# A change to a kernel

A Trainium2 kernel in raw Bass. Each change is traced through the code before it is run; then its result is given, and at the end why.

## The inputs

From the reference program:

~~~python
kernel_name = 'mk_cond_seq_d2_seqx_r8_a44a9b'
~~~

The reference program's inputs, by name, type and shape:

~~~text
x: float32 [16, 128, 128]
cond_1024: float32 [16, 128]
mask_BxS_bk1: bool [16, 128]
L0_cond_norm1_w: float32 [128]
L0_cond_film1_w: float32 [128, 256]
L0_cond_film1_b: float32 [256]
L0_cond_q_w: float32 [128, 128]
L0_cond_q_b: float32 [128]
L0_cond_k_w: float32 [128, 128]
L0_cond_k_b: float32 [128]
L0_cond_v_w: float32 [128, 128]
L0_cond_v_b: float32 [128]
L0_cond_proj_w: float32 [128, 128]
L0_cond_proj_b: float32 [128]
L0_cond_norm2_w: float32 [128]
L0_cond_film2_w: float32 [128, 256]
L0_cond_film2_b: float32 [256]
L0_cond_mlp_w1: float32 [128, 512]
L0_cond_mlp_b1: float32 [512]
L0_cond_mlp_w2: float32 [512, 128]
L0_cond_mlp_b2: float32 [128]
L1_cond_qkv_w: float32 [384, 128]
L1_cond_qkv_b: float32 [384]
L1_cond_proj_w: float32 [128, 128]
L1_cond_proj_b: float32 [128]
L1_cond_fc1_w: float32 [512, 128]
L1_cond_fc1_b: float32 [512]
L1_cond_fc2_w: float32 [128, 512]
L1_cond_fc2_b: float32 [128]
L1_cond_ada_w: float32 [768, 128]
L1_cond_ada_b: float32 [768]
~~~

## The kernel

This version passes the check below. Parts that the changes do not touch are left out, as marked.

~~~python
from contextlib import ExitStack
import concourse.bass as bass
from concourse import mybir
F32 = mybir.dt.float32
F32R = mybir.dt.float32r
BF16 = mybir.dt.bfloat16
I32 = mybir.dt.int32
ALU = mybir.AluOpType
ACT = mybir.ActivationFunctionType
AX = mybir.AxisListType
B, N, C = 16, 128, 128
H, HD = 16, 8
F = 4 * C
FC = F // C
G = 4
# ... lines 16 to 18 left out
MROW = 12
# ... lines 20 to 33 left out
def build(nc, x, weights, rows, mask, mask_t, gates, out):
    with ExitStack() as ctx:
        def sb(name, shape, dt=F32):
            return ctx.enter_context(nc.sbuf_tensor(name, shape, dt))
        def sem(name):
            return ctx.enter_context(nc.semaphore(name))
        W = sb("W", [128, W_ALL])
        R = sb("R", [128, R_ALL])
        xs = sb("xs", [N, B, C])
        xb = sb("xb", [N, B, C])
# ... lines 44 to 52 left out
        ident = sb("ident", [128, 128])
        identb = sb("identb", [128, 128], BF16)
        xn = [sb(f"xn{u}", [N, G, C]) for u in range(2)]
# ... lines 56 to 65 stand in the diff
        arden = sb("arden", [N, 2, G])
        wvp = sb("wvp", [C, C])
# ... lines 68 to 76 left out
        gate = sb("gate", [N, B, 2, C])
        pbias1 = sb("pbias1", [N, C])
        bcol1 = sb("bcol1", [C, N])
        gtmp = sb("gtmp", [N, G, C])
        mask_i = sb("mask_i", [128, B, N], I32)
        maskt_i = sb("maskt_i", [N, B], I32)
        valid = sb("valid", [N, B])
        mod32 = sb("mod32", [128, 32])
        sel_f = sb("sel_f", [128, 4])
        row_amp = sb("row_amp", [128, 1])
# ... lines 87 to 93 stand in the diff
        qbv = [sb(f"qbv{u}", [N, C]) for u in range(2)]
        qk = [sb(f"qk{u}", [N, 2, H, HD]) for u in range(2)]
# ... lines 96 to 107 stand in the diff
        onT = [sb(f"onT{u}", [C, N]) for u in range(2)]
        attn = [sb(f"attn{u}", [N, C]) for u in range(2)]
        ps = ctx.enter_context(nc.psum_tensor("ps", [128, 8, 512], F32))
        def bank(i):
            return ps[:, i, :].rearrange("p (g n) -> p g n", g=G)
# ... lines 113 to 120 left out
        COL = {"q_b": 0, "k_b": 1, "v_b": 2, "n1": 3, "n2": 4, "film1": 5, "film2": 7, "mlp_b1": 9}
        COL1 = {"ada": 0, "v_b": 6, "fc1": 7}
# ... lines 123 to 132 stand in the diff
        PER_GROUP = 2 * G + 2
        def stats_end(k, g):
            return PER_GROUP * (G * k + g + 1)
        def settled(eng):
            eng.sem_inc(s["settled"], 1)
        def batch(t, b):
            return t[:, bass.ds(b, 1), :].rearrange("p a c -> p (a c)")
        block = ctx.enter_context(nc.Block())
        @block.sync
        def _(sp):
            sp.dma_start(xs[:, 0:G], x[:, 0:G]).then_inc(s["x_in0"], 16)
            for n, (a, b) in enumerate((("q", "x_end"), ("ada", "qkv"), ("mlp1", "m_end"), ("qkv", None))):
                a, b = W_AT[a], W_AT[b] if b else W_ALL
                sp.dma_start(W[:, a:b], weights[:, a:b]).then_inc(s[("w_attn0", "w_ada", "w_mlp0", "w_block1")[n]], 16)
                if n == 0:
                    for g in range(1, 4):
                        sp.dma_start(xs[:, G * g:G * g + G], x[:, G * g:G * g + G]).then_inc(s[f"x_in{g}"], 16)
# ... lines 150 to 152 left out
            sp.dma_start(gate[:], gates.rearrange("b f -> (b f)").partition_broadcast(128)).then_inc(s["gate_in"], 16)
            for g in range(4):
                sp.wait_ge(s["d_res"], g + 1)
                sp.dma_start(out[:, G * g:G * g + G], xs[:, G * g:G * g + G]).then_inc(s["y_out"], 16)
            sp.wait_ge(s["y_out"], 64)
        @block.tensor
        def _(pe):
            mm = nc.tensor.matmul
            def transposes(dst, src, signal):
                for j in range(G):
                    ins = nc.tensor.transpose(dst[:, j], src[:, j], ident[:])
# ... lines 164 to 167 left out
            def a_qkv(g):
# ... lines 169 to 173 left out
                for j in range(G):
                    ins = mm(bank(3)[:, j], hT[u][:, j], wvp[:], start=True, stop=True, skip_group_check=True)
                ins.then_inc(s["a_V"], 1)
            def a_scores(g):
# ... lines 178 to 180 left out
                for j in range(G):
                    ins = mm(bank(4 + 3 * u)[:, j], qT[u][:, j], kT[u][:, j], start=True, stop=True, skip_group_check=True)
# ... lines 183 to 187 left out
            def a_weighted(g):
# ... lines 189 to 191 left out
                for j in range(G):
                    ins = mm(bank(6)[:, j], pT0[g % 2][:, j], v0[g % 2][:, j], start=True, stop=True, skip_group_check=True)
                ins.then_inc(s["a_PV"], 1)
            def m_norm(p, g, t_bank):
                pe.wait_ge(s[p + "xn"], g + 1)
                if g:
                    pe.wait_ge(s[p + "h"], g)
                transposes(bank(t_bank), xn[g % 2], s[p + "T"])
            def m_up(p, g, w1, h_bank, chunks=range(FC)):
                for f in chunks:
# ... lines 202 to 205 left out
                    mm(ps[:, h_bank + f, :], w(w1, C, C * f), hT[g % 2][:], start=True, stop=True).then_inc(s[p + "M1"], 1)
            def m_down(p, g, w2, o_bank):
# ... lines 208 to 210 left out
                for j in range(G):
                    for f in range(FC):
                        ins = mm(bank(o_bank)[:, j], hid[g % 2][:, f, j], w(w2, C, C * f),
                                 start=(f == 0), stop=(f == FC - 1), skip_group_check=True)
                ins.then_inc(s[p + "M2"], 1)
            def front_a(b, u):
                pe.wait_ge(s["c_xc"], b + 1)
                nc.tensor.transpose(ps[:, 6, 0:N], xc[u][:], ident[:]).then_inc(s["c_Tx"], 1)
            def front_b(b, u):
                pe.wait_ge(s["c_h"], b + 1)
                mm(ps[:, 4, 0:2 * C], hc[u][:], w("qkv", 2 * C), start=True, stop=True).then_inc(s["c_QK"], 1)
                mm(ps[:, 7, 0:C], hc[u][:], w("qkv", C, 2 * C), start=True, stop=True).then_inc(s["c_V"], 1)
            def split_rows(u, n, t):
                return qkx[u][:, n].rearrange("n (t r) s d -> n t (r s d)", t=4)[:, t]
            def front_q(b, u):
                pe.wait_ge(s["c_lo"], 2 * b + 1)
                for t in range(4):
                    ins = nc.tensor.transpose(bank(6)[:, t], split_rows(u, 0, t), ident[:])
# ... lines 229 to 274 stand in the diff
                    pe.wait_ge(s["c_v"], b + 1)
                    if not isinstance(b, int) or b:
# ... lines 277 to 286 stand in the diff
                pe.wait_ge(s["c_oT"], b + 1)
                for e in range(2):
                    ins = nc.tensor.transpose(ps[:, 5, 128 * e:128 * e + 128], oT[u][:, e], ident[:])
                ins.then_inc(s["c_T2"], 1)
            def back_b(b, u):
                pe.wait_ge(s["c_on"], b + 1)
                nc.tensor.transpose(ps[:, 4, 0:N], on[u][:].rearrange("n h d -> n (h d)"), ident[:]).then_inc(s["c_T3"], 1)
# ... lines 294 to 324 stand in the diff
                ins = mm(ps[:, 7, B * j:B * j + B], w(("film1", "film2")[j // 2], C, C * (j % 2)), w("cond", B),
                         start=(j == 0), stop=True, skip_group_check=True)
            ins.then_inc(s["film_mm"], 1)
# ... lines 328 to 330 left out
            mm(ps[:, 6, 0:C], w("vt"), w("proj"), start=True, stop=True).then_inc(s["wvp_mm"], 1)
            pe.wait_ge(s["bcol_ok"], 1)
            mm(ps[:, 5, 0:C], bcol[:], w("proj"), start=True, stop=True).then_inc(s["wvp_mm"], 1)
# ... lines 334 to 349 left out
            m_norm("b_", 1, 0)
# ... lines 351 to 353 left out
            pe.wait_ge(s["w_ada"], 16)
            pe.wait_ge(s["silu_ok"], 1)
# ... lines 356 to 361 stand in the diff
                         skip_group_check=True)
            ins.then_inc(s["gate_mm"], 1)
# ... lines 364 to 367 left out
            mm(ps[:, 6, 0:C], bcol1[:], w("proj1"), start=True, stop=True).then_inc(s["bias_mm"], 1)
            m_norm("b_", 2, 0)
            m_down("b_", 0, "mlp2", 5)
            m_up("b_", 2, "mlp1", 1)
            m_norm("b_", 3, 0)
# ... lines 373 to 377 left out
            front_a(0, 0)
            pe.wait_ge(s["b_gelu"], 4 * FC)
            front_b(0, 0)
# ... lines 381 to 395 stand in the diff
            m_norm("d_", 1, 6)
            back_a(B - 1, 1)
            m_up("d_", 0, "fc1", 0, range(2))
            back_b(B - 1, 1)
            m_up("d_", 0, "fc1", 0, range(2, 4))
            back_c(B - 1, 1)
            m_up("d_", 1, "fc1", 0)
            m_norm("d_", 2, 6)
            m_down("d_", 0, "fc2", 7)
            m_up("d_", 2, "fc1", 0)
# ... lines 406 to 411 left out
        def _(act):
            a = nc.scalar.activation
            act.dma_start(W[:, 0:W_AT["q"]], weights[:, 0:W_AT["q"]]).then_inc(s["w_film"], 16)
            act.dma_start(R[:, :], rows.partition_broadcast(128)).then_inc(s["rows_in"], 16)
            act.dma_start(mask_i[:], mask.rearrange("b n -> (b n)").partition_broadcast(128)).then_inc(s["mask_in"], 16)
            act.dma_start(maskt_i[:], mask_t).then_inc(s["mask_in"], 16)
            act.wait_ge(s["w_film"], 16)
            a(cond_e[:], w("cond", B), ACT.Exp, scale=-1.0).then_inc(s["silu_e"], 1)
            def affine(p, g, k, src):
                act.wait_ge(s[p + "T"], g + 1)
                for j in range(G):
                    b = G * g + j
                    ins = a(hT[g % 2][:, j], src[:, j], ACT.Identity, bias=shift[:, k, b:b + 1],
# ... lines 425 to 463 left out
            def front_h(b, u):
                act.wait_ge(s["c_Tx"], b + 1)
                act.wait_ge(s["ada_ok"], 1)
                a(hc[u][:], ps[:, 6, 0:N], ACT.Identity, bias=shift[:, 2, bass.ds(b, 1)],
                  scale=scale[:, 2, bass.ds(b, 1)]).then_inc(s["c_h"], 1)
            def front_v(b, u):
                act.wait_ge(s["c_V"], b + 1)
                v = ps[:, 7, 0:C].rearrange("n (a k d) -> n a k d", k=2, d=HD)
                slots = vx[u][:].rearrange("n (a z) -> n a z", z=64)
                for k in range(2):
                    ins = a(slots[:, :, 48 * k:48 * k + HD], v[:, :, k], ACT.Copy)
                ins.then_inc(s["c_v"], 1)
            def front_hi(b, u):
                for n, (ready, slots, signal) in enumerate((("c_q", slice(0, 2), "c_hiq"), ("c_k", slice(0, 4, 2), "c_hik"))):
                    act.wait_ge(s[ready], b + 1)
                    a(qkx[u][:, n, :, slots].bitcast(F32R), qk[u][:, n].unsqueeze(2).broadcast_to((N, H, 2, HD)),
                      ACT.Copy).then_inc(s[signal], 1)
# ... lines 481 to 486 stand in the diff
                    a(pT[u][:, 2 * e:2 * e + 2], ps[:, 2 * e:2 * e + 2, :].rearrange("n r (t q) -> n r t q", t=4),
                      ACT.Exp, scale=HD ** -0.5).then_inc(s["c_exp"], 1)
# ... lines 489 to 517 stand in the diff
            gelus("d_", 0, ACT.Gelu_apprx_tanh, "cols1", COL1["fc1"], 0)
            gelus("d_", 1, ACT.Gelu_apprx_tanh, "cols1", COL1["fc1"], 0)
            affine("d_", 2, 3, bank(6))
            gelus("d_", 2, ACT.Gelu_apprx_tanh, "cols1", COL1["fc1"], 0)
            affine("d_", 3, 3, bank(6))
            gelus("d_", 3, ACT.Gelu_apprx_tanh, "cols1", COL1["fc1"], 0)
        @block.vector
        def _(dve):
            v = nc.vector
            v.memset(half[:], -0.5).then_inc(s["half_ok"], 1)
            def statistics(k, g):
                ok = s["stats_ok"]
                base = stats_end(k, g) - PER_GROUP
                if base:
                    dve.wait_ge(ok, base)
                for j in range(G):
                    v.bn_stats(bn[:, j], xs[:, G * g + j]).then_inc(ok, 1)
                for j in range(G):
                    dve.wait_ge(ok, base + j + 1)
                    v.bn_aggr(agg[:, j], bn[:, j]).then_inc(ok, 1)
                ve = var_eps[:, k, G * g:G * g + G]
                dve.wait_ge(ok, base + 2 * G)
                if k < 2:
                    v.tensor_tensor(mean_sq[:], agg[:, :, 0], agg[:, :, 0], ALU.mult).then_inc(ok, 1)
# ... lines 542 to 547 left out
            def m_norm(p, k, g):
                dve.wait_ge(s[p + "pow"], g + 1)
                if g > 1:
                    dve.wait_ge(s[p + "T"], g - 1)
                for j in range(G):
                    b = G * g + j
                    if k == 1:
                        ins = v.tensor_scalar(xn[g % 2][:, j], xs[:, b], rstd[:, 1, b:b + 1], None, ALU.mult)
                    else:
                        ins = v.tensor_scalar(xn[g % 2][:, j], xs[:, b], mean[:, 1, b:b + 1], rstd[:, 3, b:b + 1],
                                              ALU.subtract, ALU.mult)
                ins.then_inc(s[p + "xn"], 1)
# ... lines 560 to 626 left out
            def b_residual(g):
# ... lines 628 to 630 left out
                v.tensor_tensor(xs[:, b:b + G], bank(5), xb[:, b:b + G], ALU.add).then_inc(s["b_res"], 1)
                dve.wait_ge(s["b_res"], g + 1)
                statistics(2, g)
            def d_residual(g):
# ... lines 635 to 638 left out
                v.tensor_tensor(gmul[g % 2][:], bank(7), gate[:, b:b + G, 1, :], ALU.mult).then_inc(s["d_gm"], 1)
                dve.wait_ge(s["d_gm"], g + 1)
                dve.wait_ge(s["d_xb"], g + 1)
                v.tensor_tensor(xs[:, b:b + G], gmul[g % 2][:], xb[:, b:b + G], ALU.add).then_inc(s["d_res"], 1)
            dve.wait_ge(s["a_res"], 12)
            statistics(1, 2)
# ... lines 645 to 651 stand in the diff
                                      1.0 if n < 2 else 0.0, ALU.add, ALU.add)
            ins.then_inc(s["ada_ok"], 1)
            dve.wait_ge(s["gate_mm"], 1)
# ... lines 655 to 662 stand in the diff
            v.tensor_scalar(row_amp[:], mod32[:, MROW:MROW + 1], -MASKED, None, ALU.mult)
            v.tensor_scalar(row_neg[:], mod32[:, MROW:MROW + 1], MASKED, None, ALU.mult).then_inc(s["selc_ok"], 1)
            dve.wait_ge(s["bias_mm"], 1)
            v.tensor_tensor(pbias1[:], ps[:, 6, 0:C], row("proj1_b"), ALU.add).then_inc(s["pbias_ok"], 1)
            b_residual(0)
            m_norm("b_", 1, 3)
            b_residual(1)
            b_residual(2)
            def front_x(b, u):
                if not isinstance(b, int) or b >= 2:
                    dve.wait_ge(s["c_Tx"], b - 1)
                settled(dve)
                v.tensor_scalar(xc[u][:], batch(xs, b), mean[:, 0, bass.ds(b, 1)], rstd[:, 2, bass.ds(b, 1)],
                                ALU.subtract, ALU.mult).then_inc(s["c_xc"], 1)
            def front_qk(b, u):
                dve.wait_ge(s["c_QK"], b + 1)
                dve.wait_ge(s["c_qbv"], b + 1)
                settled(dve)
                v.scalar_tensor_tensor(out=qk[u][:, 0].rearrange("n h d -> n (h d)"), in0=ps[:, 4, 0:C],
                                       scalar=valid[:, bass.ds(b, 1)], in1=qbv[u][:], op0=ALU.mult, op1=ALU.add)\
                    .then_inc(s["c_q"], 1)
                v.tensor_tensor(qk[u][:, 1].rearrange("n h d -> n (h d)"), ps[:, 4, C:2 * C], row("qk_b", C, C), ALU.add)\
                    .then_inc(s["c_k"], 1)
# ... lines 686 to 699 stand in the diff
                dve.wait_ge(s["c_nm"], 4 * b + 1)
                settled(dve)
                v.scalar_tensor_tensor(out=rest, in0=m, scalar=valid[:, bass.ds(b, 1)], in1=nm[u][:, :, 0:4],
                                       op0=ALU.mult, op1=ALU.subtract).then_inc(s["c_nm"], 1)
                dve.wait_ge(s["c_nm"], 4 * b + 2)
                v.tensor_copy(nm[u][:, :, 4:8], rest).then_inc(s["c_nm"], 1)
                dve.wait_ge(s["c_nm"], 4 * b + 3)
# ... lines 707 to 713 stand in the diff
                v.reciprocal(rden[u][:], o[:, :, HD]).then_inc(s["c_rden"], 1)
                dve.wait_ge(s["c_rden"], b + 1)
                v.tensor_tensor(on[u][:], o[:, :, 0:HD], rden[u][:].unsqueeze(2).broadcast_to((N, 16, HD)), ALU.mult)\
                    .then_inc(s["c_on"], 1)
            def turned_o(b, u):
                dve.wait_ge(s["c_T3"], b + 1)
                v.tensor_copy(onT[u][:], ps[:, 4, 0:N]).then_inc(s["c_onT"], 1)
            def gated(b, u):
                dve.wait_ge(s["c_pr"], b + 1)
                dve.wait_ge(s["gate_in"], 16)
                settled(dve)
                v.tensor_tensor(attn[u][:], ps[:, 5, 0:C], gate[:, bass.ds(b, 1), 0, :].rearrange("p a c -> p (a c)"),
                                ALU.mult).then_inc(s["c_at"], 1)
            def next_statistics(b):
                dve.wait_ge(s["c_res"], b + 1)
                settled(dve)
                v.bn_stats(bn_c[:], batch(xs, b)).then_inc(s["c_st"], 1)
                dve.wait_ge(s["c_st"], 4 * b + 1)
                settled(dve)
                v.bn_aggr(agg_c[:], bn_c[:]).then_inc(s["c_st"], 1)
                dve.wait_ge(s["c_st"], 4 * b + 2)
# ... lines 735 to 774 stand in the diff
            m_norm("d_", 3, 2)
            next_statistics(B - 1)
            d_residual(0)
            m_norm("d_", 3, 3)
# ... lines 779 to 782 left out
        def _(pool):
            p = nc.gpsimd
            for m in (ident, identb):
                p.memset(m[:], 0.0).then_inc(s["ident_ok"], 1)
            pool.wait_ge(s["ident_ok"], 2)
# ... lines 788 to 793 stand in the diff
                else:
                    pool.wait_ge(s["c_st"], 4 * G * (g + 1))
# ... lines 796 to 798 left out
            def bias_add(g, bias, signal):
                b = G * g
                p.tensor_tensor(xb[:, b:b + G], xs[:, b:b + G], bias.unsqueeze(1).broadcast_to((N, G, C)), ALU.add)\
                    .then_inc(signal, 1)
            def a_norm(g):
# ... lines 804 to 807 left out
                for j in range(G):
                    b = G * g + j
                    ins = p.tensor_scalar(xn[g % 2][:, j], xs[:, b], rstd[:, 0, b:b + 1], 0.0, ALU.mult, ALU.add)
                ins.then_inc(s["a_xn"], 1)
# ... lines 812 to 814 left out
            p.tensor_scalar(bcol[:], ident[:], 0.0, col("cols0", COL["v_b"]), ALU.mult, ALU.add).then_inc(s["bcol_ok"], 1)
# ... lines 816 to 825 left out
            p.tensor_scalar(bcol1[:], ident[:], 0.0, col("cols1", COL1["v_b"]), ALU.mult, ALU.add).then_inc(s["bcol_ok"], 1)
# ... lines 827 to 830 left out
                pool.wait_ge(s["a_res"], G * (g + 1))
                bias_add(g, row("mlp_b2"), s["b_xb"])
# ... lines 833 to 863 stand in the diff
                    pool.wait_ge(s[signal], b + 1)
                    p.tensor_tensor(qkx[u][:, n, :, lo].bitcast(F32R), qk[u][:, n].unsqueeze(2).broadcast_to((N, H, 2, HD)),
                                    qkx[u][:, n, :, hi], ALU.subtract).then_inc(s["c_lo"], 1)
            def residual(b, u):
                pool.wait_ge(s["c_at"], b + 1)
# ... lines 869 to 897 stand in the diff
                                ALU.mult).then_inc(s["d_gp"], 1)
                pool.wait_ge(s["d_gp"], g + 1)
                p.tensor_tensor(xb[:, b:b + G], xs[:, b:b + G], gtmp[:], ALU.add).then_inc(s["d_xb"], 1)
                pool.wait_ge(s["d_xb"], g + 1)
# ... lines 902 to 908 stand in the diff
            root(3, 3, s["d_pow"])
            for g in range(1, 4):
                d_bias(g)
def kernel(**inputs):
    import numpy as np
    import concourse.bacc as bacc
    from concourse.bass_utils import run_bass_kernel_spmd
    a = {k: np.asarray(v) for k, v in inputs.items()}
    l0 = {k[8:]: v for k, v in a.items() if k.startswith("L0_cond_")}
    l1 = {k[8:]: v for k, v in a.items() if k.startswith("L1_cond_")}
# ... lines 919 to 926 stand in the diff
                         l0["film2_b"], l0["mlp_b1"]),
# ... lines 928 to 936 stand in the diff
    in_map = {
        "x": np.ascontiguousarray(a["x"].transpose(1, 0, 2)),
        "weights": np.ascontiguousarray(np.concatenate([packed[n] for n, size in _W if size], axis=1)),
        "rows": np.concatenate([l0["proj_b"], l0["mlp_b2"], l1["qkv_b"][:2 * C], l1["proj_b"], l1["fc2_b"],
                                ada_b[2], ada_b[5]]),
        "mask": a["mask_BxS_bk1"].astype(np.int32),
        "mask_t": np.ascontiguousarray(a["mask_BxS_bk1"].T).astype(np.int32),
# ... lines 944 to 951 left out
~~~

## The check

Each version is built for the chip and then run in the instruction-level simulator with its race detector on. The run must end, and the outputs must be finite and agree with the reference within bounds. A version can fail by a data race, a semaphore race, a deadlock, NaN or inf, wrong values, a read of memory that it has not written, or a refusal by the build. The simulator fills memory that was never written with NaN and refuses most reads of bytes that still belong to an earlier tile. The race detector takes semaphore waits and drains, with what follows from them, as order. Queue order serves between TensorE's matmuls and transposes, except in the row-tile case below; on another engine it does not order a compute instruction's write after an earlier compute instruction's read, whatever the distance. It also counts as data races, when nothing orders them, two engines on one PSUM bank and 32-partition quadrant, reads included; two matmuls from different row tiles of one tiling mode into one bank and quadrant; and two Pool instructions in which different Q7 cores both read or both write the same 16 partitions, the cores being counted from each operand's start partition. A wait on an engine's compute instruction covers its earlier compute instructions. Most reads of SBUF or PSUM bytes last written under another tensor's name are refused, padding included.

## Change 1, to the kernel above

~~~diff
--- before.py
+++ after.py
@@ -56,10 +56,8 @@
         hT = [sb(f"hT{u}", [C, G, N]) for u in range(2)]
         scale = sb("scale", [C, 4, B])
         shift = sb("shift", [C, 4, B])
-        qT = [sb(f"qT{u}", [C, G, N]) for u in range(2)]
-        kT = [sb(f"kT{u}", [C, G, N]) for u in range(2)]
-        v0 = [sb(f"av{u}", [N, G, C]) for u in range(2)]
-        p0 = [sb(f"ap{u}", [N, G, N]) for u in range(2)]
+        shared = sb("shared", [128, 8, G, N])
+        qT, kT, v0, p0 = ([shared[:, 2 * n + u] for u in range(2)] for n in range(4))
         pT0 = [sb(f"apT{u}", [N, G, N]) for u in range(2)]
         amax = sb("amax", [N, 2, G])
         aden = sb("aden", [N, 2, G])
@@ -87,7 +85,12 @@
         row_neg = sb("row_neg", [128, 1])
         mask_term = sb("mask_term", [128, B, N], BF16)
         sel_base = sb("sel_base", [128, 4, N], BF16)
-        pick_mask = sb("pick_mask", [128, N], BF16)
+        upto = sb("upto", [128, 128])
+        mask_b = sb("mask_b", [128, B, N], BF16)
+        first = sb("first", [N, B])
+        nofirst = [sb(f"nofirst{u}", [N, N]) for u in range(2)]
+        keep = [sb(f"keep{u}", [N, N]) for u in range(2)]
+        turn_k = [sb(f"turn_k{u}", [N, N], F32R) for u in range(2)]
         sel = [sb(f"sel{u}", [128, 4, N], BF16) for u in range(2)]
         xc = [sb(f"xc{u}", [N, C]) for u in range(2)]
         hc = [sb(f"hc{u}", [C, N]) for u in range(2)]
@@ -96,12 +99,14 @@
         qkx = [sb(f"qkx{u}", [N, 2, H, 4, HD]) for u in range(2)]
         qxT = [sb(f"qxT{u}", [128, 4, N], F32R) for u in range(2)]
         kxT = [sb(f"kxT{u}", [128, 4, N], F32R) for u in range(2)]
+        qdiag = [sb(f"qdiag{u}", [128, 4, 4, N], F32R) for u in range(2)]
+        kdiag = [sb(f"kdiag{u}", [128, 4, 4, N], F32R) for u in range(2)]
         vx = [sb(f"vx{u}", [N, 8 * 64]) for u in range(2)]
         nmax = [sb(f"nmax{u}", [N, 16]) for u in range(2)]
         mrest = [sb(f"mrest{u}", [N, 16]) for u in range(2)]
         nm = [sb(f"nm{u}", [N, 4, 32], BF16) for u in range(2)]
-        nmT = [sb(f"nmT{u}", [128, N], BF16) for u in range(2)]
-        pT = [sb(f"pT{u}", [N, 4, 4, N]) for u in range(2)]
+        nmdiag = [sb(f"nmdiag{u}", [128, 4, N], BF16) for u in range(2)]
+        pT = [shared[:, 4 * u:4 * u + 4] for u in range(2)]
         oT = [sb(f"oT{u}", [128, 2, N]) for u in range(2)]
         rden = [sb(f"rden{u}", [N, 16]) for u in range(2)]
         on = [sb(f"on{u}", [N, 16, HD]) for u in range(2)]
@@ -123,10 +128,10 @@
         names = """settled x_in0 x_in1 x_in2 x_in3 w_film w_attn0 w_ada w_mlp0 w_block1 rows_in mask_in gate_out gate_in y_out
             ident_ok half_ok stats_ok film_mm film_one film_ok silu_e silu_one silu_ok
             ada_mm ada_ok gate_mm gate_ok bias_mm wvp_mm wvp_ok bias_ok bcol_ok pbias_ok
-            valid_ok mod32_ok selc_ok mterm_ok selbase_ok pick_ok c_vinit
+            valid_ok mod32_ok selc_ok mterm_ok selbase_ok upto_ok maskb_ok diag_ok c_first c_keep c_turn c_vinit
             a_pow a_xn a_xb a_T a_h a_Q a_K a_V a_qT a_kT a_v a_S a_max a_exp a_PT a_pT a_PV a_rden a_res
             b_pow b_xn b_xb b_T b_h b_M1 b_gelu b_M2 b_res
-            c_pow c_xb c_gp c_nv c_sel c_qbv c_xc c_Tx c_h c_QK c_V c_q c_k c_v c_hiq c_hik c_lo c_Tq c_Tk c_qT c_kT
+            c_pow c_xb c_gp c_nv c_sel c_qbv c_xc c_Tx c_h c_QK c_V c_q c_k c_v c_hiq c_hik c_lo c_Tq c_Tk c_qT c_kT c_qd c_kd
             c_S c_max c_nm c_NT c_nmT c_ST c_exp c_PV c_oT c_T2 c_rden c_on c_T3 c_onT c_pr c_at c_res c_st
             d_pow d_xn d_xb d_T d_h d_M1 d_gelu d_M2 d_gm d_gp d_res""".split()
         s = {n: sem(n) for n in names}
@@ -229,46 +234,41 @@
                 ins.then_inc(s["c_Tq"], 1)
             def front_k(b, u):
                 pe.wait_ge(s["c_lo"], 2 * b + 2)
+                pe.wait_ge(s["c_turn"], b + 1)
                 pe.wait_ge(s["c_v"], b + 1)
                 for t in range(4):
-                    ins = nc.tensor.transpose(bank(7)[:, t], split_rows(u, 1, t), ident[:])
+                    ins = mm(bank(7)[:, t], split_rows(u, 1, t).bitcast(F32R), turn_k[u][:], start=True, stop=True,
+                             skip_group_check=True)
                 ins.then_inc(s["c_Tk"], 1)
-            def rows_of(r):
-                return slice(32 * r, 32 * r + 32)
-            def scores(b, u, e, first):
-                if e == 0:
-                    pe.wait_ge(s["c_sel"], b + 1)
-                if not first:
-                    pe.wait_ge(s["c_exp"], 2 * b + e - 1)
-                for r in (2 * e, 2 * e + 1):
-                    mm(ps[:, r, :], pick_mask[rows_of(r), :], sel[u][rows_of(r)], start=True, stop=False,
-                       skip_group_check=True)
-                if e == 0:
-                    pe.wait_ge(s["c_qT"], b + 1)
-                    pe.wait_ge(s["c_kT"], b + 1)
+            def scores(b, u, back):
+                pe.wait_ge(s["c_qT"], b + 1)
+                pe.wait_ge(s["c_kd"], b + 1)
                 for t in range(4):
-                    for r in (2 * e, 2 * e + 1):
-                        ins = mm(bank(r)[:, t], qxT[u][rows_of(r), t], kxT[u][rows_of(r), t], start=False, stop=True,
-                                 skip_group_check=True)
-                ins.then_inc(s["c_S"], 1)
-            def scores_t(b, u, e):
-                pe.wait_ge(s["c_max"], 2 * b + e + 1)
+                    if back and t % 2 == 0:
+                        pe.wait_ge(s["c_exp"], 2 * b + t // 2 - 1)
+                    ins = mm(ps[:, t, :], qxT[u][:, t], kdiag[u][:, t], start=True, stop=True)
+                    if t % 2:
+                        ins.then_inc(s["c_S"], 1)
+            def scores_t(b, u):
+                pe.wait_ge(s["c_kT"], b + 1)
+                pe.wait_ge(s["c_qd"], b + 1)
                 for t in range(4):
-                    for r in (2 * e, 2 * e + 1):
-                        mm(bank(r)[:, t], kxT[u][rows_of(r), t], qxT[u][rows_of(r), t], start=(t == 0), stop=False,
-                           skip_group_check=True)
-            def turn_maxima(b, u):
+                    if t % 2 == 0:
+                        pe.wait_ge(s["c_max"], 2 * b + t // 2 + 1)
+                    mm(ps[:, t, :], kxT[u][:, t], qdiag[u][:, t], start=True, stop=False, skip_group_check=True)
+            def turn_maxima(b, u, front):
+                if front:
+                    pe.wait_ge(s["c_k"], b + 2)
                 pe.wait_ge(s["c_nm"], 4 * b + 4)
-                nc.tensor.transpose(ps[:, 6, 0:N // 2].bitcast(BF16), nm[u][:].rearrange("n r k -> n (r k)"),
+                nc.tensor.transpose(ps[:, 4, 256:256 + N // 2].bitcast(BF16), nm[u][:].rearrange("n r k -> n (r k)"),
                                     identb[:]).then_inc(s["c_NT"], 1)
-            def subtract_maxima(b, u, e):
-                if e == 0:
-                    pe.wait_ge(s["c_nmT"], b + 1)
+            def subtract_maxima(b, u):
+                pe.wait_ge(s["c_nmT"], b + 1)
+                pe.wait_ge(s["c_sel"], b + 1)
                 for t in range(4):
-                    for r in (2 * e, 2 * e + 1):
-                        ins = mm(bank(r)[:, t], sel[u][rows_of(r), t], nmT[u][rows_of(r), :], start=False, stop=True,
-                                 skip_group_check=True)
-                ins.then_inc(s["c_ST"], 1)
+                    ins = mm(ps[:, t, :], sel[u][:, t], nmdiag[u][:], start=False, stop=True, skip_group_check=True)
+                    if t % 2:
+                        ins.then_inc(s["c_ST"], 1)
             def weighted(b, u, e):
                 pe.wait_ge(s["c_exp"], 2 * b + e + 1)
                 if e == 0:
@@ -277,10 +277,11 @@
                         pe.wait_ge(s["c_at"], b)
                     else:
                         pe.wait_ge(s["b_res"], 4)
-                v = vx[u][:].rearrange("n (e t s c) -> n e t s c", e=2, t=4, s=2)
+                v = vx[u][:].rearrange("n (e j s c) -> n e j s c", e=2, j=4, s=2)
+                p = pT[u].rearrange("n (e t) (k s) q -> n e (t k) s q", e=2, k=2)
                 for s2 in range(2):
-                    for t in range(4):
-                        ins = mm(ps[32 * t:32 * t + 32, 5, N * e:N * e + N], v[:, e, t, s2], pT[u][:, 2 * e + s2, t],
+                    for j in range(4):
+                        ins = mm(ps[32 * j:32 * j + 32, 5, N * e:N * e + N], v[:, e, j, s2], p[:, e, j, s2],
                                  start=(s2 == 0), stop=(s2 == 1), skip_group_check=True)
                 ins.then_inc(s["c_PV"], 1)
             def back_a(b, u):
@@ -294,31 +295,28 @@
             def back_c(b, u):
                 pe.wait_ge(s["c_onT"], b + 1)
                 mm(ps[:, 5, 0:C], onT[u][:], w("proj1"), start=True, stop=True).then_inc(s["c_pr"], 1)
-            def step(b, u, first=False, last=False):
-                scores(b, u, 0, first)
-                scores(b, u, 1, first)
-                if not last:
-                    front_a(b + 1, 1 - u)
-                if not first:
+            def step(b, u, back=True, front=True, ahead=True):
+                scores(b, u, back)
+                if front:
+                    front_b(b + 1, 1 - u)
+                if back:
                     weighted(b - 1, 1 - u, 0)
                     weighted(b - 1, 1 - u, 1)
-                if not last:
-                    front_b(b + 1, 1 - u)
-                scores_t(b, u, 0)
-                turn_maxima(b, u)
-                scores_t(b, u, 1)
-                subtract_maxima(b, u, 0)
-                subtract_maxima(b, u, 1)
-                if not first:
+                scores_t(b, u)
+                if back:
                     back_a(b - 1, 1 - u)
-                if not last:
+                if front:
                     front_q(b + 1, 1 - u)
-                    pe.wait_ge(s["c_k"], b + 2)
-                if not first:
+                turn_maxima(b, u, front)
+                subtract_maxima(b, u)
+                if back:
                     back_b(b - 1, 1 - u)
-                if not last:
+                if front:
                     front_k(b + 1, 1 - u)
-                if not first:
+                if ahead:
+                    pe.wait_ge(s["c_qT"], b + 2)
+                    front_a(b + 2, u)
+                if back:
                     back_c(b - 1, 1 - u)
             pe.wait_ge(s["w_film"], 16)
             for j in range(4):
@@ -356,6 +354,9 @@
             for n, j in enumerate((1, 4, 0, 3)):
                 ins = mm(ps[:, 6, B * n:B * n + B], w("ada", C, C * j), silu[:], start=(n == 0), stop=True,
                          skip_group_check=True)
+            pe.wait_ge(s["upto_ok"], 2)
+            pe.wait_ge(s["valid_ok"], 1)
+            ins = mm(ps[:, 6, 4 * B:5 * B], upto[:], valid[:], start=False, stop=True, skip_group_check=True)
             ins.then_inc(s["ada_mm"], 1)
             for n, j in enumerate((2, 5)):
                 ins = mm(ps[0:B, 7, C * n:C * n + C], silu[:], w("ada", C, C * j), start=(n == 0), stop=True,
@@ -381,15 +382,16 @@
             m_down("b_", 3, "mlp2", 5)
             front_q(0, 0)
             front_k(0, 0)
-            pe.wait_ge(s["pick_ok"], 1)
-            pe.wait_ge(s["c_vinit"], 8)
-            step(0, 0, first=True)
+            pe.wait_ge(s["c_qT"], 1)
+            front_a(1, 1)
+            pe.wait_ge(s["c_vinit"], 10)
+            step(0, 0, back=False)
             step(1, 1)
             with pe.Fori(0, B // 2 - 2) as i:
                 step(2 * i + 2, 0)
                 step(2 * i + 3, 1)
-            step(B - 2, 0)
-            step(B - 1, 1, last=True)
+            step(B - 2, 0, ahead=False)
+            step(B - 1, 1, front=False, ahead=False)
             m_norm("d_", 0, 6)
             weighted(B - 1, 1, 0)
             weighted(B - 1, 1, 1)
@@ -481,6 +483,12 @@
             def front_q(b, u):
                 act.wait_ge(s["c_Tq"], b + 1)
                 a(qxT[u][:], bank(6), ACT.Copy).then_inc(s["c_qT"], 1)
+            def front_qdiag(b, u):
+                act.wait_ge(s["c_qT"], b + 1)
+                for r in range(4):
+                    rows = slice(32 * r, 32 * r + 32)
+                    ins = a(qdiag[u][rows, :, r], qxT[u][rows], ACT.Copy)
+                ins.then_inc(s["c_qd"], 1)
             def weights_of(b, u):
                 for e in range(2):
                     act.wait_ge(s["c_ST"], 2 * b + e + 1)
@@ -489,29 +497,34 @@
             def back_o(b, u):
                 act.wait_ge(s["c_PV"], 2 * b + 2)
                 a(oT[u][:], ps[:, 5, 0:2 * N].rearrange("p (e n) -> p e n", e=2), ACT.Copy).then_inc(s["c_oT"], 1)
-            def step(b, u, first=False, last=False):
-                if not last:
-                    front_h(b + 1, 1 - u)
-                if not first:
-                    back_o(b - 1, 1 - u)
-                if not last:
+            def step(b, u, back=True, front=True, ahead=True):
+                if front:
                     front_v(b + 1, 1 - u)
                     front_hi(b + 1, 1 - u)
+                if back:
+                    back_o(b - 1, 1 - u)
+                if front:
+                    front_q(b + 1, 1 - u)
                 weights_of(b, u)
-                if not last:
-                    front_q(b + 1, 1 - u)
+                if front:
+                    front_qdiag(b + 1, 1 - u)
+                if ahead:
+                    front_h(b + 2, u)
             front_h(0, 0)
-            act.wait_ge(s["c_vinit"], 4)
+            act.wait_ge(s["c_vinit"], 6)
             front_v(0, 0)
             front_hi(0, 0)
             front_q(0, 0)
-            step(0, 0, first=True)
+            act.wait_ge(s["diag_ok"], 4)
+            front_qdiag(0, 0)
+            front_h(1, 1)
+            step(0, 0, back=False)
             step(1, 1)
             with act.Fori(0, B // 2 - 2) as i:
                 step(2 * i + 2, 0)
                 step(2 * i + 3, 1)
-            step(B - 2, 0)
-            step(B - 1, 1, last=True)
+            step(B - 2, 0, ahead=False)
+            step(B - 1, 1, front=False, ahead=False)
             affine("d_", 0, 3, bank(6))
             back_o(B - 1, 1)
             affine("d_", 1, 3, bank(6))
@@ -645,7 +658,12 @@
             m_norm("b_", 1, 2)
             dve.wait_ge(s["a_res"], 16)
             statistics(1, 3)
+            dve.wait_ge(s["mask_in"], 32)
+            v.tensor_copy(valid[:], maskt_i[:]).then_inc(s["valid_ok"], 1)
+            dve.wait_ge(s["valid_ok"], 1)
             dve.wait_ge(s["ada_mm"], 1)
+            v.scalar_tensor_tensor(out=first[:], in0=ps[:, 6, 4 * B:5 * B], scalar=1.0, in1=valid[:], op0=ALU.is_equal,
+                                   op1=ALU.mult)
             for n, j in enumerate((1, 4, 0, 3)):
                 dst = scale[:, 2 + n, :] if n < 2 else shift[:, n, :]
                 ins = v.tensor_scalar(dst, ps[:, 6, B * n:B * n + B], col("cols1", COL1["ada"] + j),
@@ -655,8 +673,6 @@
             v.tensor_tensor(gate_rows[:].rearrange("b g c -> b (g c)"), ps[0:B, 7, 0:2 * C], row("gate_b", 2 * C)[0:B, :],
                             ALU.add).then_inc(s["gate_ok"], 1)
             dve.wait_ge(s["ident_ok"], 4)
-            dve.wait_ge(s["mask_in"], 32)
-            v.tensor_copy(valid[:], maskt_i[:]).then_inc(s["valid_ok"], 1)
             v.tensor_reduce(mod32[:], ident[:].rearrange("p (r k) -> p k r", r=4), AX.X, ALU.add).then_inc(s["mod32_ok"], 1)
             dve.wait_ge(s["mod32_ok"], 1)
             v.tensor_reduce(sel_f[:], mod32[:, 0:12].rearrange("p (k t) -> p t k", t=4), AX.X, ALU.add)
@@ -686,14 +702,19 @@
             def front_k(b, u):
                 dve.wait_ge(s["c_Tk"], b + 1)
                 v.tensor_copy(kxT[u][:], bank(7)).then_inc(s["c_kT"], 1)
+                dve.wait_ge(s["c_kT"], b + 1)
+                for r in range(4):
+                    rows = slice(32 * r, 32 * r + 32)
+                    ins = v.tensor_copy(kdiag[u][rows, :, r], kxT[u][rows])
+                ins.then_inc(s["c_kd"], 1)
             def maxima(b, u, e):
                 dve.wait_ge(s["c_S"], 2 * b + e + 1)
                 v.tensor_reduce(nmax[u][:, 8 * e:8 * e + 8],
-                                ps[:, 2 * e:2 * e + 2, :].rearrange("n r (t k) -> n (r t) k", t=4), AX.X, ALU.max,
+                                ps[:, 2 * e:2 * e + 2, :].rearrange("n t (r k) -> n (t r) k", r=4), AX.X, ALU.max,
                                 negate=True).then_inc(s["c_max"], 1)
             def split_max(b, u):
-                m = nmax[u][:].rearrange("n (r t) -> n r t", r=4)
-                rest = mrest[u][:].rearrange("n (r t) -> n r t", r=4)
+                m = nmax[u][:].rearrange("n (t r) -> n r t", r=4)
+                rest = mrest[u][:].rearrange("n (t r) -> n r t", r=4)
                 dve.wait_ge(s["c_max"], 2 * b + 2)
                 settled(dve)
                 v.tensor_scalar(nm[u][:, :, 0:4], m, valid[:, bass.ds(b, 1)], None, ALU.mult).then_inc(s["c_nm"], 1)
@@ -707,7 +728,10 @@
                 v.tensor_tensor(nm[u][:, :, 8:12], rest, nm[u][:, :, 4:8], ALU.subtract).then_inc(s["c_nm"], 1)
             def turned_max(b, u):
                 dve.wait_ge(s["c_NT"], b + 1)
-                v.tensor_copy(nmT[u][:], ps[:, 6, 0:N // 2].bitcast(BF16)).then_inc(s["c_nmT"], 1)
+                for r in range(4):
+                    rows = slice(32 * r, 32 * r + 32)
+                    ins = v.tensor_copy(nmdiag[u][rows, r], ps[rows, 4, 256:256 + N // 2].bitcast(BF16))
+                ins.then_inc(s["c_nmT"], 1)
             def normalise(b, u):
                 o = ps[:, 5, 0:256].rearrange("n (h z) -> n h z", z=16)
                 dve.wait_ge(s["c_T2"], b + 1)
@@ -735,40 +759,43 @@
                 settled(dve)
                 v.tensor_copy(mean[:, 1, bass.ds(b, 1)], agg_c[:, 0:1]).then_inc(s["c_st"], 1)
                 v.tensor_scalar(var_eps[:, 3, bass.ds(b, 1)], agg_c[:, 1:2], EPS, None, ALU.add).then_inc(s["c_st"], 1)
-            def step(b, u, first=False, last=False, second=False):
-                if not last:
-                    front_x(b + 1, 1 - u)
+            def step(b, u, back=True, front=True, ahead=True, stats=True):
                 maxima(b, u, 0)
+                if front:
+                    front_qk(b + 1, 1 - u)
                 maxima(b, u, 1)
                 split_max(b, u)
-                if not last:
-                    front_qk(b + 1, 1 - u)
                 turned_max(b, u)
-                if not first and not second:
+                if back:
+                    normalise(b - 1, 1 - u)
+                if ahead:
+                    front_x(b + 2, u)
+                if back:
+                    turned_o(b - 1, 1 - u)
+                if front:
+                    front_k(b + 1, 1 - u)
+                if back:
+                    gated(b - 1, 1 - u)
+                if stats:
                     next_statistics(b - 2)
-                if not first:
-                    normalise(b - 1, 1 - u)
-                    turned_o(b - 1, 1 - u)
-                if not last:
-                    front_k(b + 1, 1 - u)
-                if not first:
-                    gated(b - 1, 1 - u)
             dve.wait_ge(s["c_pow"], 1)
             front_x(0, 0)
             front_qk(0, 0)
             b_residual(3)
+            dve.wait_ge(s["diag_ok"], 4)
             front_k(0, 0)
+            front_x(1, 1)
             dve.wait_ge(s["c_pow"], 4)
-            step(0, 0, first=True)
-            step(1, 1, second=True)
+            step(0, 0, back=False, stats=False)
+            step(1, 1, stats=False)
             with dve.Fori(0, B // 2 - 2) as i:
                 step(2 * i + 2, 0)
                 step(2 * i + 3, 1)
-            step(B - 2, 0)
-            step(B - 1, 1, last=True)
+            step(B - 2, 0, ahead=False)
+            step(B - 1, 1, front=False, ahead=False)
             m_norm("d_", 3, 0)
+            m_norm("d_", 3, 1)
             next_statistics(B - 2)
-            m_norm("d_", 3, 1)
             normalise(B - 1, 1)
             turned_o(B - 1, 1)
             gated(B - 1, 1)
@@ -788,6 +815,10 @@
             for m in (ident, identb):
                 p.affine_select(out=m[:], in_=m[:], compare_op=ALU.not_equal, fill=1.0, base=0,
                                 pattern=[[-1, 128]], channel_multiplier=1).then_inc(s["ident_ok"], 1)
+            p.memset(upto[:], 1.0).then_inc(s["upto_ok"], 1)
+            pool.wait_ge(s["upto_ok"], 1)
+            p.affine_select(out=upto[:], in_=upto[:], compare_op=ALU.is_ge, fill=0.0, base=0,
+                            pattern=[[1, 128]], channel_multiplier=-1).then_inc(s["upto_ok"], 1)
             def root(k, g, signal):
                 if k < 3:
                     pool.wait_ge(s["stats_ok"], stats_end(k, g))
@@ -833,31 +864,46 @@
             for u in range(2):
                 p.memset(vx[u][:], 0.0).then_inc(s["c_vinit"], 1)
                 p.memset(nm[u][:], 0.0).then_inc(s["c_vinit"], 1)
-            pool.wait_ge(s["c_vinit"], 4)
+                p.memset(nmdiag[u][:], 0.0).then_inc(s["c_vinit"], 1)
+            pool.wait_ge(s["c_vinit"], 6)
             for u in range(2):
                 for k in range(2):
                     z = vx[u][:].rearrange("n (a z) -> n a z", z=64)[:, :, 48 * k + HD:48 * k + HD + 1]
                     p.memset(z, 1.0).then_inc(s["c_vinit"], 1)
+            for m in qdiag + kdiag:
+                p.memset(m[:].bitcast(F32), 0.0).then_inc(s["diag_ok"], 1)
+            pool.wait_ge(s["mask_in"], 32)
+            p.tensor_scalar(mask_b[:].rearrange("p b n -> p (b n)"), mask_i[:].rearrange("p b n -> p (b n)"), 1.0, 0.0,
+                            ALU.mult, ALU.add).then_inc(s["maskb_ok"], 1)
             pool.wait_ge(s["selc_ok"], 1)
             p.tensor_scalar(mask_term[:].rearrange("p b n -> p (b n)"), mask_i[:].rearrange("p b n -> p (b n)"),
                             row_amp[:, 0:1], row_neg[:, 0:1], ALU.mult, ALU.add).then_inc(s["mterm_ok"], 1)
             root(2, 0, s["c_pow"])
             p.tensor_copy(sel_base[:], sel_f[:].unsqueeze(2).broadcast_to((128, 4, N))).then_inc(s["selbase_ok"], 1)
-            p.tensor_copy(pick_mask[:], mod32[:, MROW:MROW + 1].broadcast_to((128, N))).then_inc(s["pick_ok"], 1)
             def prepare(b, u):
-                if not isinstance(b, int) or b >= 2:
-                    pool.wait_ge(s["c_ST"], 2 * b - 2)
                 settled(pool)
                 p.tensor_tensor(qbv[u][:], row("qk_b"), valid[:, bass.ds(b, 1)].broadcast_to((N, C)), ALU.mult)\
                     .then_inc(s["c_qbv"], 1)
+                one = first[:, bass.ds(b, 1)].broadcast_to((N, N))
+                p.tensor_tensor(nofirst[u][:], ident[:], one, ALU.subtract).then_inc(s["c_first"], 1)
+                p.tensor_tensor(gtmp[:, u], gate[:, bass.ds(b, 1), 0, :].rearrange("p a c -> p (a c)"), pbias1[:], ALU.mult)\
+                    .then_inc(s["c_gp"], 1)
+                pool.wait_ge(s["c_first"], b + 1)
+                settled(pool)
+                p.tensor_tensor(keep[u][:], nofirst[u][:], mask_b[:, bass.ds(b, 1), :].rearrange("p a n -> p (a n)"),
+                                ALU.mult).then_inc(s["c_keep"], 1)
+                pool.wait_ge(s["c_gp"], b + 1)
+                settled(pool)
+                p.tensor_tensor(batch(xb, b), batch(xs, b), gtmp[:, u], ALU.add).then_inc(s["c_xb"], 1)
+                pool.wait_ge(s["c_keep"], b + 1)
+                settled(pool)
+                p.tensor_tensor(turn_k[u][:], keep[u][:], one, ALU.add).then_inc(s["c_turn"], 1)
+                if not isinstance(b, int) or b >= 2:
+                    pool.wait_ge(s["c_ST"], 2 * b - 2)
+                    settled(pool)
                 p.tensor_tensor(sel[u][:], sel_base[:], mask_term[:, bass.ds(b, 1), :].broadcast_to((128, 4, N)), ALU.add)\
                     .then_inc(s["c_sel"], 1)
                 p.tensor_copy(nm[u][:, :, MROW], valid[:, bass.ds(b, 1)].broadcast_to((N, 4))).then_inc(s["c_nv"], 1)
-                p.tensor_tensor(gtmp[:, u], gate[:, bass.ds(b, 1), 0, :].rearrange("p a c -> p (a c)"), pbias1[:], ALU.mult)\
-                    .then_inc(s["c_gp"], 1)
-                pool.wait_ge(s["c_gp"], b + 1)
-                settled(pool)
-                p.tensor_tensor(batch(xb, b), batch(xs, b), gtmp[:, u], ALU.add).then_inc(s["c_xb"], 1)
             def lower(b, u):
                 for n, (hi, lo, signal) in enumerate(((slice(0, 2), slice(2, 4), "c_hiq"),
                                                       (slice(0, 4, 2), slice(1, 4, 2), "c_hik"))):
@@ -869,29 +915,32 @@
                 pool.wait_ge(s["c_xb"], b + 1)
                 settled(pool)
                 p.tensor_tensor(batch(xs, b), attn[u][:], batch(xb, b), ALU.add).then_inc(s["c_res"], 1)
-            def step(b, u, first=False, last=False):
-                if not last:
-                    prepare(b + 1, 1 - u)
+            def step(b, u, back=True, front=True, ahead=True):
+                if front:
                     lower(b + 1, 1 - u)
-                if not first:
+                if ahead:
+                    prepare(b + 2, u)
+                if back:
                     residual(b - 1, 1 - u)
             pool.wait_ge(s["mterm_ok"], 1)
             pool.wait_ge(s["selbase_ok"], 1)
             pool.wait_ge(s["gate_in"], 16)
             pool.wait_ge(s["pbias_ok"], 1)
             pool.wait_ge(s["valid_ok"], 1)
-            pool.wait_ge(s["c_vinit"], 8)
+            pool.wait_ge(s["c_vinit"], 10)
+            pool.wait_ge(s["maskb_ok"], 1)
             prepare(0, 0)
             root(2, 1, s["c_pow"])
+            prepare(1, 1)
             lower(0, 0)
             root(2, 2, s["c_pow"])
             root(2, 3, s["c_pow"])
-            step(0, 0, first=True)
+            step(0, 0, back=False)
             step(1, 1)
             with pool.Fori(0, B // 2 - 2) as i:
                 step(2 * i + 2, 0)
                 step(2 * i + 3, 1)
-            step(B - 2, 0)
+            step(B - 2, 0, ahead=False)
             def d_bias(g):
                 b = G * g
                 p.tensor_tensor(gtmp[:], gate[:, b:b + G, 1, :], row("fc2_b").unsqueeze(1).broadcast_to((N, G, C)),
@@ -902,7 +951,7 @@
             root(3, 0, s["d_pow"])
             root(3, 1, s["d_pow"])
             root(3, 2, s["d_pow"])
-            step(B - 1, 1, last=True)
+            step(B - 1, 1, front=False, ahead=False)
             residual(B - 1, 1)
             pool.wait_ge(s["c_res"], B)
             d_bias(0)
@@ -919,8 +968,6 @@
     def columns(*vectors):
         cols = np.concatenate([v.reshape(-1, 128) for v in vectors]).T
         return np.concatenate([cols, np.zeros((128, 16 - cols.shape[1]), np.float32)], axis=1)
-    order = np.arange(C).reshape(4, 2, 2, HD).transpose(1, 0, 2, 3).reshape(-1)
-    qkv = l1["qkv_w"].T
     packed = {
         "cond": a["cond_1024"].T, "film1": l0["film1_w"], "film2": l0["film2_w"],
         "cols0": columns(l0["q_b"], l0["k_b"], l0["v_b"], l0["norm1_w"], l0["norm2_w"], l0["film1_b"],
@@ -928,9 +975,9 @@
         "q": l0["q_w"], "k": l0["k_w"], "vt": l0["v_w"].T, "proj": l0["proj_w"], "mlp1": l0["mlp_w1"],
         "mlp2": l0["mlp_w2"].reshape(FC, 128, C).transpose(1, 0, 2).reshape(128, F),
         "ada": l1["ada_w"].T,
-        "cols1": columns(l1["ada_b"], l1["qkv_b"][2 * C:][order], l1["fc1_b"]),
-        "qkv": np.concatenate([qkv[:, :2 * C], qkv[:, 2 * C:][:, order]], axis=1),
-        "proj1": l1["proj_w"].T[order], "fc1": l1["fc1_w"].T,
+        "cols1": columns(l1["ada_b"], l1["qkv_b"][2 * C:], l1["fc1_b"]),
+        "qkv": l1["qkv_w"].T,
+        "proj1": l1["proj_w"].T, "fc1": l1["fc1_w"].T,
         "fc2": l1["fc2_w"].T.reshape(FC, 128, C).transpose(1, 0, 2).reshape(128, F),
     }
     ada_b = l1["ada_b"].reshape(6, C)
~~~

### Trace

1. The hunks in order.
- Layer 0's `qT`, `kT`, `v0`, `p0` become slices of `shared` [128, 8, G, N], and `pT` becomes `shared[:, 4u:4u+4]`.
- New tensors: `upto`, `mask_b`, `first`, `nofirst`, `keep`, `turn_k`, `qdiag`, `kdiag`, `nmdiag`. `pick_mask` and `nmT` go.
- Semaphores: eight new ones; `pick_ok` goes.
- PE: `front_k` becomes a matmul with `turn_k`. Scores become full-K matmuls against block-diagonal operands on banks 0-3. The maxima transpose moves from bank 6 to bank 4 columns 256-319. `weighted` is re-indexed, `step` is reordered, and `front_a` runs two batches ahead.
- PE setup: a prefix-count matmul into bank 6 columns 64-79.
- ACT, DVE and Pool: diagonal fills, reordered steps, `prepare` two ahead.
- Host: the V permutation is dropped.

2. Space. Added bytes per partition: 512 + 4096 + 64 + 3072 + 32768 + 2048. Removed: 768, plus 16384 by aliasing. Net growth is 25408 bytes. `W_ALL` is in left-out lines. The printed shapes and the packed weight list suggest roughly 175 KiB against about 208 usable, with the left-out tensors on top, so it likely fits.

3. Aliasing. Does `pT[0]` overwrite live `qT`/`kT`, or `pT[1]` live `v0`/`p0`? ACT writes `pT` after `c_ST`. PE raises that long after its layer-0 matmuls, and behind waits (`c_nmT`, `c_max`) that descend from `a_res` 16. The bytes share the name `shared`, so no foreign-name read arises.

4. Prefix count. `pattern=[[1,128]], channel_multiplier=-1` with `is_ge` keeps i >= p, so the matmul gives the count of valid m <= n. `start=False` lands on bank 6 columns whose bits the n == 0 matmul cleared, so it overwrites, as the Trainium skill's PSUM page states. PE waits `upto_ok` 2 and `valid_ok` 1. DVE now makes `valid` before waiting `ada_mm`, which avoids the cycle provided `a_res` 16 does not need later PE work; lines 334-349 and 351-353 are left out. `m_norm("b_", 1, 0)` already stands before this point, which makes a finished attention phase likely.

5. `first` has no increment of its own. Can Pool read it early, since `valid_ok` now fires before it is written? Pool also waits `pbias_ok`, raised by a later DVE instruction, and that covers `first`.

6. `turn_k` values: (ident - first)·mask + first. Valid column: ident. Masked column: selects the first valid key. Hence the row maximum runs over valid keys only, which replaces `pick_mask`. The high and low halves times 0 or 1 are unharmed. The later `sel` term on `MROW` still masks keys in the transposed scores.

7. `prepare(b+2)` reuse. The write of `turn_k[u]` must follow PE `front_k(b)`. Pool first runs `lower(b+1)`, waiting `c_hiq` b+2, which needs `c_q`, which needs `c_QK` b+2 from PE `front_b(b+1)`, issued after `front_k(b)`. PE completes in order. The same chain covers `keep` and `gtmp[:, u]`, because PE `front_k(b)` waits `c_turn` b+1, a Pool instruction after both readers. `nofirst` is covered by the wait on `c_keep`. `sel` and `nm` wait `c_ST` 2(b+2)-2 = 2b+2, which is `subtract_maxima(b)` complete.

8. `c_nv` has no printed waiter. `turn_maxima(b)` follows `front_q(b)` on `c_lo` 2b+1. `lower(b)` comes after `prepare(b)` on Pool: prologue `prepare(0)`, `prepare(1)`, `lower(0)`; later `prepare(b)` in step b-2 and `lower(b)` in step b-1. Covered.

9. Diagonals. Memsets give `diag_ok` 4, waited by both ACT and DVE before the first fill. Off-diagonal blocks stay zero for ever. `kdiag` waits `c_kT` and `qdiag` waits `c_qT`. Rewriting at b+1 follows `c_Tk` or `c_Tq` b+2, which PE raises after `scores(b-1)` and `scores_t(b-1)`. `scores` waits `c_kd`, so DVE's own earlier read of `kxT` is covered, and `c_qd` does the same for ACT. Might the F32 memset of a tensor read as F32R be refused? The view is the same tensor, zero is exact, and the Trainium skill does not say otherwise; a small residual risk.

10. `nmdiag`: memsets count into `c_vinit`, 6 then 10. DVE writes it after `c_NT`, which PE raises after waiting `c_vinit` 10. ACT's threshold 6 covers the zeroing of both `vx`; the ones columns are disjoint from its writes.

11. Bank 4. `front_b(b+1)` writes 0-255; `front_qk` reads; `turn_maxima` waits `c_k` b+2. DVE reads 256-319; `subtract_maxima` waits `c_nmT` before `back_b` writes. `back_c` waits `c_onT` before the next `front_b`. At b = 15, `front` is false, and the earlier `c_onT` closes it.

12. Banks 6 and 7. `front_a(b+2)` waits `c_qT` b+2. The next `front_q` follows `front_b`, which waits `c_h`. `front_k` waits `c_v`; the next `front_b` follows `scores`, which waits `c_kd`. Closed.

13. Banks 0-3. In `scores`, t = 0 waits `c_exp` 2b-1 and t = 2 waits 2b: exactly the halves of batch b-1. `c_S` and `c_ST` rise at t = 1 and 3, two per batch, matching 2b+e+1. `scores_t` waits `c_max` 2b+1 and 2b+2. ACT reads banks 0-1 while PE writes 2-3.

14. Head order. `pT` dims are head = 8e + 4t + 2k + s; with j = 2t + k this is 8e + 2j + s, and `vx` slot a = 4e + j, half s holds the same head. The (t k) merge has steps 512 and 256 and is regular. The output is in natural order, so dropping `order` on V, its bias and `proj1` is consistent. `nmax` is "(t r)", viewed as r t, matching `sel`.

15. Deadlock, middle step b = 2. DVE: maxima 0, `front_qk(3)`, maxima 1, split, turned, `normalise(1)`, `front_x(4)`, `turned_o(1)`, `front_k(3)`, `gated(1)`, statistics of 0. PE: scores, `front_b(3)`, `weighted(1)`, `scores_t`, `back_a(1)`, `front_q(3)`, maxima, subtract, `back_b(1)`, `front_k(3)`, `front_a(4)`, `back_c(1)`. ACT: V, hi, `back_o(1)`, `front_q(3)`, exp, `qdiag`, `front_h(4)`. Pool: `lower(3)`, `prepare(4)` on `c_ST` 6, `residual(1)`. Each wait points to an earlier entry. The loop covers 2-13, and step 13 prepares batch 15.

16. Tail. The swapped `m_norm("d_", 3, 1)` waits `d_pow` 2; Pool's `root(3, 1)` needs `c_st` 32, long met. `gated(15)` rewriting `attn[1]` follows statistics of 13, which waits `c_res` 14. Clear.

17. Forecast: a pass. The riskiest new access is Pool's early rewrite of `turn_k`/`keep`, closed by `lower(b+1)` waiting `c_hiq` ahead of `prepare(b+2)`. Residual doubt lies in the F32R memset view and the hidden PE order near the ada matmuls.

Verdict before the run: it passes the check (chance of passing: 80 in 100).

### Result

The version failed with a data race.

~~~text
RaceCondition: Single-core race (core 0)
WRITE(vx0) without proper synchronization with prior op READ(vx0) which is PE instruction #241, but this WRITE is only synchronized with PE instructions through #240.
Prior Instruction I-431 :  PE Matmult wait:S[b_res]>=4 out=[dt.float32@ps_set+2560:[[4096, 32], [1, 128]]] in=[dt.float32@shared_set:[[4096, 128], [1, 128]], dt.float32@vx0_set:[[512, 128], [1, 32]]] start_tensor_calc=True stop_tensor_calc=False tile_size=(128, 32) tile_position=(0, 0) 
Current Instruction I-1126 : ACT Activation wait:S[c_V]>=3 out=[dt.float32@vx0_set:[[512, 128], [64, 8], [1, 8]]] in=[dt.float32@ps_set+3584:[[4096, 128], [16, 8], [1, 8]], 0, 1, 0] func=ActivationFunctionType.Copy 
~~~

## Trying a fix

The current instruction is ACT's `front_v(2, 0)`: it waits `c_V` >= 3 and writes `vx0`. The prior one is PE #241, the first matmul of `weighted(0, 0, 0)`, which waits `b_res` >= 4 and reads `vx0`. In PE's `step(1, 1)`, `front_b(2, 0)` raises `c_V` to 3 before `weighted(0, 0, 0)` is issued, so that wait reaches only #240. Before the change, ACT ran `back_o(b - 1)`, which waits `c_PV` 2b, ahead of `front_v(b + 1)`. The change put `front_v` first. A repair must order every `vx` overwrite after both halves of `weighted(b - 1)`. Moving `back_o` forward again reuses its existing wait and covers the loop too. The other ring overwritten after `weighted`, `pT`, is covered by `c_ST`.

~~~diff
--- before.py
+++ after.py
@@ -499,10 +499,9 @@
                 a(oT[u][:], ps[:, 5, 0:2 * N].rearrange("p (e n) -> p e n", e=2), ACT.Copy).then_inc(s["c_oT"], 1)
             def step(b, u, back=True, front=True, ahead=True):
+                if back:
+                    back_o(b - 1, 1 - u)
                 if front:
                     front_v(b + 1, 1 - u)
                     front_hi(b + 1, 1 - u)
-                if back:
-                    back_o(b - 1, 1 - u)
-                if front:
                     front_q(b + 1, 1 - u)
                 weights_of(b, u)
~~~

`back_o(b - 1)` waits for both `c_PV` increments of that batch, so `front_v(b + 1)` follows every read of the same `vx` slot. The new risk is a cycle. PE's `weighted(b - 1)` needs only `c_exp` and `c_at` from earlier work and stands before `front_q(b + 1)`, so none arises. No count or space changes. A second race hidden by the first, or a numeric fault not yet reached, remains the main doubt. Chance of passing: 84 in 100.

The patched version passed the check.

The run confirms that the order `back_o` before `front_v` closes the race and that no second fault shows; the patched version was not run on a chip. It cures the fault, though `front_hi`, which does not write `vx`, is also held behind `back_o`, as it was before the change. A `c_PV` wait inside `front_v` would still hold `front_hi`, which stands after it in ACT's queue; only the copy of `back_o` would no longer stand ahead of it. "needs only `c_exp` and `c_at`" is false: `weighted(0)` waits `b_res` 4, and the first half of every batch also waits `c_v`; both are raised by earlier work, so no cycle arises.

## Why change 1 failed

The deciding rule comes from the check: a wait on an engine's compute instruction covers that one and its earlier compute instructions, and no later one. Before the change a second guard stood on PE, which issued both `weighted` calls ahead of `front_b`. The Trainium skill's architecture page calls unsynced concurrent access to the same memory a real hazard. A chip could therefore multiply batch 0's weights by batch 2's V (not run).

The trace in hindsight. Step 15 stopped short; its deadlock walk holds. It set down both orders, "PE: scores, `front_b(3)`, `weighted(1)`" and "ACT: V, hi, `back_o(1)`", but tested them for deadlock only. No step asked who still reads `vx[1 - u]` when `front_v` rewrites it. Step 10 saw `vx` only at its first filling with zeros and ones; step 12 treated `c_v` only for bank 7; steps 7 and 9 made the reuse test for Pool's buffers and the diagonals and not for `vx`.

Step 17 is the false step: it forecasts a pass and names the wrong riskiest access; the Pool chain it cites does hold. Step 7 has a slip: the `c_turn` instruction is itself the reader of `keep`, not one after it; the wait covers it all the same. The space sum of step 2 recounts to 25408. The patched version passed, so the residual doubts of step 17, the F32R memset view and the hidden PE order, did not come true in the check.

To carry over. When a software pipeline is reordered, take each buffer that is rewritten, find the waits ahead of the rewrite, and check for every reader that an instruction raising one of those semaphores still is, or is ordered after, that reader's last read of the buffer.
